# A change to a kernel

A Trainium2 kernel in raw Bass. Each change is traced through the code before it is run; then its result is given, and at the end why.

## The inputs

The reference program's inputs, by name, type and shape:

~~~text
L0_attn_x: float32 [16, 512, 128]
L0_attn_gate_w: float32 [8, 128]
L0_attn_q_w: float32 [128, 128]
L0_attn_k_w: float32 [8, 128, 128]
L0_attn_v_w: float32 [8, 128, 128]
L0_attn_fmq1_w: float32 [16, 16]
L0_attn_fmq2_w: float32 [16, 16]
L0_attn_fmk1_w: float32 [16, 16]
L0_attn_fmk2_w: float32 [16, 16]
L0_attn_norm_w: float32 [16]
L0_attn_o_w: float32 [128, 128]
L0_ffn_lin0_w: float32 [128, 128]
L0_ffn_lin0_b: float32 [128]
L0_ffn_swi1_w1: float32 [128, 128]
L0_ffn_swi1_b1: float32 [128]
L0_ffn_swi1_w2: float32 [128, 128]
L0_ffn_swi1_b2: float32 [128]
L0_ffn_gate_w: float32 [8, 128]
L0_ffn_exp_w1: float32 [8, 128, 128]
L0_ffn_exp_w3: float32 [8, 128, 128]
L0_ffn_exp_w2: float32 [8, 128, 128]
L0_ffn_sh_w1: float32 [128, 256]
L0_ffn_sh_w3: float32 [128, 256]
L0_ffn_sh_w2: float32 [256, 128]
L0_ffn_lin1_w: float32 [128, 128]
L0_ffn_lin1_b: float32 [128]
L0_ffn_swi2_w1: float32 [128, 128]
L0_ffn_swi2_b1: float32 [128]
L0_ffn_swi2_w2: float32 [128, 128]
L0_ffn_swi2_b2: float32 [128]
L0_c: float32 [16, 128]
L0_wmod: float32 [128, 768]
~~~

## The kernel

This version passes the check below. Parts that the changes do not touch are left out, as marked.

~~~python
from contextlib import ExitStack
import concourse.bass as bass
from concourse import mybir
ALU = mybir.AluOpType
ACT = mybir.ActivationFunctionType
AX = mybir.AxisListType
F32 = mybir.dt.float32
F32R = mybir.dt.float32r
BF16 = mybir.dt.bfloat16
U32 = mybir.dt.uint32
I32 = mybir.dt.int32
P = 128
D = 128
NB = 16
S = 512
NT = S // P
TILES = NB * NT
E = 8
TOPA = 2
TOPF = 4
CAP = 256
H = 8
DK = 16
ROW = 2 * D
KV = 3 * P
SUPER = (4, 4, 4, 4)
BLOCKS = tuple(-(-(NT * TOPA * n + E - 1) // 4) * 4 for n in SUPER)
NS = len(SUPER)
B0 = tuple(sum(SUPER[:s]) for s in range(NS + 1))
C0 = tuple(sum(BLOCKS[:s]) for s in range(NS + 1))
# ... lines 31 to 35 left out
LOW = -1.0e30
# ... lines 37 to 42 left out
def adaln_block(nc, x, gate_wT, q_w, k_w, v_wT, fmT, norm_c, o_wT, lin0, lin0_b, s1w1, s1b1, s1w2, s1b2, fgateT,
                ew1, ew3, ew2, shw1, shw3, shw2, lin1, lin1_b, s2w1, s2b1, s2w2, s2b2, cT, wmod, out):
    ctx = ExitStack()
    with ctx:
        def sb(name, shape, dt=F32):
            return ctx.enter_context(nc.sbuf_tensor(name, shape, dt))
        def sem(name):
            return ctx.enter_context(nc.semaphore(name))
# ... lines 51 to 53 left out
        bank = [ctx.enter_context(nc.psum_tensor(f"bank{i}", [P, 512], F32)) for i in range(4)]
        wide = ctx.enter_context(nc.psum_tensor("wide", [P, 4, 512], F32))
        bank += [wide[:, i, :] for i in range(4)]
        PASSES = ((0, 0), (1, 0), (0, 1))
# ... lines 58 to 64 stand in the diff
        column = sb("column", [P, P])
        eslot = sb("eslot", [P, E])
        mods = sb("mods", [P, 6, NB])
        gF = sb("gF", [P, E])
        mat = sb("mat", [P, 6, P])
        bias = sb("bias", [P, 6])
# ... lines 71 to 73 left out
        wslot = sb("wslot", [P, TILES, TOPA])
# ... lines 75 to 81 left out
        def pb(name, shape, dt=F32):
            return pa.enter_context(nc.sbuf_tensor(name, shape, dt))
        kvw = pb("kvw", [P, E * KV])
        kvv = kvw[:, :].rearrange("p (e c) -> p e c", c=KV)
        oT = pb("oT", [P, P])
        gA = pb("gA", [P, E])
        pp = ExitStack()
        def kept(name, shape, dt=F32):
            return pp.enter_context(nc.sbuf_tensor(name, shape, dt))
        gst = kept("gst", [P, 2, NT * TOPA, D])
        NV = NT * H + NT
        var = kept("var", [P, NV])
# ... lines 94 to 96 left out
        work = kept("work", [P, 4, S])
# ... lines 98 to 100 left out
        RT = 4 * NT
        choice = kept("choice", [P, 5, RT, E])
        left, one, equal, picked, ex = (choice[:, i, :, :] for i in range(5))
        top = kept("top", [P, RT])
# ... lines 105 to 108 left out
        tw = [gst[:, i // 2, 4 * (i % 2):4 * (i % 2) + 4, :].rearrange("p a (t e) -> p (a t) e", e=E) for i in range(4)]
# ... lines 110 to 113 left out
        counts = spare[:, 640:640 + 3 * P].rearrange("p (s e t) -> p s e t", s=3, e=E)
# ... lines 115 to 119 left out
        steps128 = tiny[:, 608:608 + NT * max(SUPER)]
        before = wq[:, :, :, :].rearrange("p b e i -> p (b e i)")[:, 0:E * E].rearrange("p (e f) -> p e f", e=E)
# ... lines 122 to 127 stand in the diff
            return ph.enter_context(nc.sbuf_tensor(name, shape, dt))
        zero = early("zero", [P, 1, ZW])
        fm = early("fm", [P, 4, P])
        kw_raw = early("kw_raw", [P, E, P])
        wmod_s = early("wmod_s", [P, 6 * P])
# ... lines 133 to 140 stand in the diff
        cT_s = early("cT_s", [P, NB])
        normc = early("normc", [P, 1])
        sgn = early("sgn", [P, NB])
        xh = early("xh", [P, 2, NT, D])
# ... lines 145 to 163 stand in the diff
        s_mask = sem("masks_made")
        s_zero = sem("zero_made")
        s_z = [sem(f"rows_zeroed{s}") for s in range(NS)]
        s_silu = sem("c_silu")
        s_mod = sem("mod_product")
        s_fold = sem("kq_folded")
# ... lines 170 to 178 left out
        s_qp = sem("q_products")
        s_q1 = sem("q1_copied")
        s_qf = sem("q_features")
        s_lgp = sem("logit_products")
        s_hb = sem("h_turned")
        s_hqh = sem("h_rows_kept")
        s_lg = sem("logits_kept")
        s_qb = sem("q_turned")
        s_hqq = sem("q_rows_kept")
        s_e0 = sem("exponent_in")
        s_e1 = sem("exponent_out")
# ... lines 190 to 201 stand in the diff
        s_lc = sem("linear_turned_copied")
        s_lp = sem("linear_products")
        w1s, w3s, w2s = (hq[:, t:t + (E + SH) // 2, :].rearrange("p t (a c) -> p (t a) c", c=P)
                         for t in range(TILES - 3 * (E + SH) // 2, TILES, (E + SH) // 2))
        s_routed = sem("tiles_routed")
# ... lines 207 to 217 left out
        def norm_stats(dve, link, mean, stats, var, t):
            link(dve.tensor_tensor(mean, stats[:, :, 1], stats[:, :, 4], ALU.add))
            link(dve.tensor_scalar(mean, mean, 0.5, None, ALU.mult))
            link(dve.tensor_tensor(t, stats[:, :, 1], stats[:, :, 4], ALU.subtract))
            link(dve.tensor_tensor(t, t, t, ALU.mult))
# ... lines 223 to 236 stand in the diff
            tiles = tiles_of(B0[s0], B0[s1])
            return [v[:, tiles, :] for v in (tw[0], tw[1], tw[3], tw[2], selp, lg)] + [v[:, tiles] for v in ta]
        count = [0]
        def chained(dve, ins):
# ... lines 241 to 246 stand in the diff
            many = s1 - s0
            chained(dve, dve.tensor_copy(pos.rearrange("p (s t) e -> p s (t e)", s=many), ps[:, :, 0:size * E]))
            chained(dve, dve.tensor_copy(upto.rearrange("p (s t) e -> p s (t e)", s=many),
                                         ps[:, :, size * E:2 * size * E]))
        def bases(dve, s0, s1, part):
            one, two, upto, t, prod, pos, m, kept, row = views(s0, s1)
            size = NT * SUPER[0]
            many, sub = s1 - s0, slice(s0, s1)
            us = upto.rearrange("p (s t) e -> p s t e", s=many)
            ps = pos.rearrange("p (s t) e -> p s t e", s=many)
            cn, sf, nk, ba = counts[:, 0:many], shift[:, 0:many], nblk[:, sub, :], base[:, sub, :]
            if part == 0:
                chained(dve, dve.tensor_tensor(cn, us[:, :, size - 1, :].unsqueeze(3).to_broadcast([P, many, E, size]),
                                               steps128[:, :].unsqueeze(1).unsqueeze(1)
                                               .to_broadcast([P, many, E, size]), ALU.is_gt))
                chained(dve, dve.tensor_reduce(nk, cn, AX.X, ALU.add))
            else:
                chained(dve, dve.tensor_tensor(sf, before[:, :, :].unsqueeze(1).to_broadcast([P, many, E, E]),
                                               nk.unsqueeze(2).to_broadcast([P, many, E, E]), ALU.mult))
                chained(dve, dve.tensor_reduce(ba, sf, AX.X, ALU.add))
                chained(dve, dve.tensor_scalar(ba, ba, float(P), None, ALU.mult))
                chained(dve, dve.tensor_tensor(ps, ps, ba.unsqueeze(2).to_broadcast([P, many, size, E]), ALU.add))
        def indices(dve, s0, s1, s):
            one, two, upto, t, prod, pos, m, kept, row = views(s0, s1)
            chained(dve, dve.tensor_tensor(prod, (one, two)[s], pos, ALU.mult))
            chained(dve, dve.tensor_reduce(row, prod, AX.X, ALU.add))
            chained(dve, dve.tensor_copy(idxs[:, tiles_of(B0[s0], B0[s1]), s], row))
        def segments(dve, s0, s1, part):
            one, two, upto, t, prod, pos, m, kept, row = views(s0, s1)
            many, nb, size, sub = s1 - s0, SUPER[0], NT * SUPER[0], slice(s0, s1)
            se, sg, lm = segend[:, sub], segbeg[:, sub], limit[:, sub]
            if part == 0:
                for s in range(s0, s1):
                    ub = upto[:, size * (s - s0):size * (s - s0 + 1), :].rearrange("p (b i) e -> p b i e", i=NT)
                    chained(dve, dve.tensor_tensor(segend[:, s], ub[:, :, NT - 1, :],
                                                   base[:, s, :].unsqueeze(1).to_broadcast([P, nb, E]), ALU.add))
            elif part == 1:
                chained(dve, dve.tensor_scalar(lm, se, -float(CAP), None, ALU.add))
                chained(dve, dve.tensor_tensor(prod.rearrange("p (b i) e -> p b i e", i=NT),
                                               pos.rearrange("p (b i) e -> p b i e", i=NT),
                                               lm.rearrange("p s b e -> p (s b) e").unsqueeze(2)
                                               .to_broadcast([P, many * nb, NT, E]), ALU.is_ge))
            else:
                chained(dve, dve.tensor_copy(sg[:, :, 0, :], base[:, sub, :]))
                chained(dve, dve.tensor_copy(sg[:, :, 1:nb, :], se[:, :, 0:nb - 1, :]))
        def table(dve, s, part):
# ... lines 293 to 324 left out
            else:
                ps = bank[3][:, 3 * P:3 * P + nk] if s else bank[2][:, 0:nk]
                dve.wait_ge(s_last, s + 1)
                chained(dve, dve.tensor_tensor(erel[:, C0[s] + 1:C0[s + 1]], ps[:, 0:nk - 1],
                                               first[:, C0[s] + 1:C0[s + 1]], ALU.subtract))
# ... lines 330 to 358 stand in the diff
            for n in range(4):
                sp.dma_start(x_all[:, n * q:(n + 1) * q, :], xv[:, n * q:(n + 1) * q, :]).then_inc(s_x[n], 16)
                if n == 0:
                    for dst, src in ((cT_s[:, :], cT), (wmod_s[:, :], wmod), (q_raw[:, :], q_w),
                                     (fm[:, :, :], fmT.rearrange("f k c -> k f c")), (gA[:, :], gate_wT),
                                     (normc[:, :], norm_c), (kw_raw[:, :, :], k_w.rearrange("e k c -> k e c"))):
                        sp.dma_start(dst, src).then_inc(s_w0, 16)
            def zero_rows(s):
                zr = BLOCKS[s] * ROW // ZW
# ... lines 368 to 375 stand in the diff
                sp.dma_start(bias[:, n:n + 1], src).then_inc(s_wts, 16)
            for dst, src in ((oT[:, :], o_wT), (gF[:, :], fgateT), (kvv[:, :, P:2 * P], v_wT.rearrange("e c k -> c e k")),
# ... lines 378 to 380 left out
                             (w1s[:, E:E + SH, :], shw1.rearrange("d (s h) -> d s h", s=SH)),
# ... lines 382 to 388 stand in the diff
        def routing_gpsimd(pool):
            made = [0]
            def link(ins):
                made[0] += 1
                ins.then_inc(s_mask, 1)
                pool.wait_ge(s_mask, made[0])
            pool.memset(zero[:, :, :], 0.0).then_inc(s_zero, 1)
# ... lines 396 to 402 stand in the diff
                                    pattern=[[-DK, H], [0, DK]], channel_multiplier=1))
            link(pool.affine_select(out=hv, in_=hv, compare_op=ALU.is_ge, fill=0.0, base=DK - 1,
# ... lines 405 to 427 left out
            link(pool.memset(ones[:, :], 1.0))
# ... lines 429 to 434 stand in the diff
                                   ALU.subtract).then_inc(s_wl, 1)
            pool.wait_ge(s_z[0], 16)
            pool.wait_ge(s_hqh, SUPER[0])
            pool.wait_ge(s_hqq, SUPER[0])
            pool.wait_ge(s_routed, 1)
# ... lines 440 to 450 stand in the diff
            act.wait_ge(s_w0, 16 * NW0)
            act.activation(cT_s[:, :], cT_s[:, :], ACT.Silu).then_inc(s_silu, 1)
            act.wait_ge(s_fold, 1)
            act.activation(q1T[:, :], bank[6][:, 0:P], ACT.Copy).then_inc(s_wcopy, 1)
            act.activation(q2T[:, :], bank[6][:, P:2 * P], ACT.Copy).then_inc(s_wcopy, 1)
            for e in range(E):
                act.wait_ge(s_fold, 2 + e)
                act.activation(kvv[:, e, 0:P], bank[e % 4][:, 0:P], ACT.Copy)
                act.activation(kvv[:, e, 2 * P:3 * P], bank[e % 4][:, P:2 * P], ACT.Copy).then_inc(s_wcopy, 1)
            def deviation(n, lo, hi):
# ... lines 461 to 471 stand in the diff
                    act.wait_ge(s_xT, i + 1)
                    act.activation(hT[:, u, :], bank[0][:, :], ACT.Identity, bias=mods[:, 0, bass.ds(i, 1)],
# ... lines 474 to 482 left out
                if at:
                    act.wait_ge(s_qb, i)
                    act.activation(hq[:, bass.ds((i - 1) * NT, NT), D:ROW],
                                   bank[7][:, :].rearrange("p (i d) -> p i d", d=D), ACT.Copy).then_inc(s_hqq, 1)
            def split_weights():
                act.wait_ge(s_wts, 16 * NW1)
# ... lines 489 to 512 stand in the diff
            for j in range(6):
                mm = pe.matmul(bank[7][:, j * NB:(j + 1) * NB], wmod_s[:, j * P:(j + 1) * P], cT_s[:, :],
                               start=True, stop=True)
            mm.then_inc(s_mod, 1)
            pe.wait_ge(s_bd, 1)
            mm = pe.matmul(bank[6][:, 0:2 * P], q_raw[:, :], fm[:, 0:2, :].rearrange("p f c -> p (f c)"),
# ... lines 519 to 528 left out
            def step(i, u, at):
# ... lines 530 to 548 left out
                if at < NB:
# ... lines 550 to 552 left out
                    pe.matmul(bank[3 + 2 * u][:, :], q2T[:, :], hT[:, u, :], start=True,
# ... lines 554 to 560 stand in the diff
                    for k in range(NT):
# ... lines 562 to 597 stand in the diff
            def stats_of(b):
                if b % QUARTER == 0:
                    dve.wait_ge(s_x[b // QUARTER], 16)
                for t in range(NT * b, NT * b + NT):
                    dve.bn_stats(stats[:, t, :], x_all[:, t, :]).then_inc(s_ch, 1)
                count[0] += NT
            def norm_of(n, lo, hi):
                tiles = tiles_of(lo, hi)
                dve.wait_ge(s_ch, count[0])
                norm_stats(dve, link, mean[:, tiles], stats[:, tiles, :], ta[0][:, tiles], ta[2][:, tiles])
                dve.sem_inc(s_var, 1)
                dve.wait_ge(s_sq, n)
                newton(dve, link, ta[1][:, tiles], ta[0][:, tiles], rstd[:, tiles], ta[2][:, tiles])
            def bound_gates():
                for j in (2, 5):
                    link(dve.tensor_scalar(sgn[:, :], mods[:, j, :], 0.0, 2.0, ALU.is_ge, ALU.mult))
                    link(dve.tensor_scalar(sgn[:, :], sgn[:, :], -1.0, None, ALU.add))
                    link(dve.tensor_tensor(mods[:, j, :], mods[:, j, :], sgn[:, :], ALU.mult))
                    link(dve.tensor_scalar(mods[:, j, :], mods[:, j, :], 0.25, None, ALU.max))
                    link(dve.tensor_tensor(mods[:, j, :], mods[:, j, :], sgn[:, :], ALU.mult))
            for b in range(QUARTER):
                stats_of(b)
            dve.wait_ge(s_mask, MASKS)
            dve.wait_ge(s_w0, 16 * NW0)
# ... lines 622 to 635 stand in the diff
                    t = b * NT + k
                    ins = dve.tensor_scalar(xh[:, u, k, :], x_all[:, t, :], mean[:, bass.ds(t, 1)],
                                            rstd[:, bass.ds(t, 1)], ALU.subtract, ALU.mult)
                ins.then_inc(s_xh, 1)
            def step(i, u, at):
                if at < NB - 1:
                    normalise(i + 1, 1 - u)
                if at:
                    dve.wait_ge(s_lgp, i)
                    dve.tensor_copy(lg[:, bass.ds((i - 1) * NT, NT), :],
                                    bank[1][:, 0:NT * E].rearrange("p (i e) -> p i e", e=E)).then_inc(s_lg, 1)
                if at < NB:
                    dve.wait_ge(s_q1, i + 1)
# ... lines 649 to 690 stand in the diff
                elif i == COUNT + 1:
                    bases(dve, 0, 1, 0)
                    bases(dve, 0, 1, 1)
# ... lines 694 to 724 stand in the diff
        s_g = [sem("rows_gathered0"), sem("rows_gathered1")]
# ... lines 726 to 758 left out
        def at(step, slot, batches=NB):
# ... lines 760 to 766 left out
        def post_pool(pool, slot):
            for k in range(NT * TOPA):
                b = at(max(k // 2, k - 2) - GATHER, slot)
                if b is not None:
                    u, s = b % 2, sum(b >= x for x in B0[1:])
                    if k == 0:
                        for i in range(2):
# ... lines 774 to 779 stand in the diff
                                            bounds_check=BLOCKS[s] * P - 1, oob_is_err=False).then_inc(s_g[u], 16)
# ... lines 781 to 788 left out
        def post_copies(act, slot):
# ... lines 790 to 798 left out
            if b is not None:
                act.wait_ge(s_fT, b + 1)
                act.activation(jh[:, :], bank[3][:, :], ACT.Identity, bias=mods[:, 3, b:b + 1],
                               scale=mods[:, 4, b:b + 1]).then_inc(s_fh, 1)
# ... lines 803 to 808 stand in the diff
# ... lines 809 to 811 left out
                act.activation(wrow[:, :, :], bank[3][0:E * NT, :].rearrange("q (b t) -> q b t", t=P),
                               ACT.Copy).then_inc(s_wc, 1)
        def post_act(act, slot):
            for half in range(2):
# ... lines 816 to 822 stand in the diff
                    ins.then_inc(s_gw, 1)
# ... lines 824 to 840 left out
        def post_pe(pe, slot):
# ... lines 842 to 872 left out
# ... lines 873 to 878 stand in the diff
# ... lines 879 to 922 left out
                def link(n, ins):
                    ins.then_inc(s_nc, 1)
                    dve.wait_ge(s_nc, CHAIN * b + n)
# ... lines 926 to 941 left out
                def link(n, ins):
                    ins.then_inc(s_rk, 1)
                    dve.wait_ge(s_rk, ROUTE * r + n)
# ... lines 945 to 1024 left out
        def load_weights(sp, b):
            if b % 4 == 0:
                sp.wait_ge(s_cw, 16 * (b // 4 + 1))
            sp.dma_start(rows_of(1 - b % 2, 0, E),
                         cw[b].unsqueeze(0).to_broadcast([P, E * NT, P])).then_inc(s_cb[b % 2], 16)
        ph = ExitStack()
# ... lines 1031 to 1040 stand in the diff
        assert NT * B0[1] >= 16
        oTs = tb("oTs", [P, 2 * P])
        ob = tb("ob", [P, 2, 2, D])
        s_ld = [sem(f"rows_loaded{i}") for i in range(3)]
        s_t = sem("rows_turned")
# ... lines 1046 to 1052 stand in the diff
        s_kx = sem("k_heads_split")
# ... lines 1054 to 1066 left out
            return 0 <= n < NBK
# ... lines 1068 to 1080 stand in the diff
            for n in ITERATIONS:
# ... lines 1082 to 1113 left out
        def attention_scalar(act):
# ... lines 1115 to 1151 left out
            def output_rows(g):
                act.wait_ge(s_ot, g + 1)
                act.wait_ge(s_kt, min(g + 3, PAIRS))
                if g >= 2:
# ... lines 1156 to 1164 stand in the diff
                    keep_outputs(h)
# ... lines 1166 to 1171 left out
                if odd and here(h + 2):
# ... lines 1173 to 1178 stand in the diff
            place = [pe.alloc_register(f"expert{i}") for i in range(4)]
            def turn(g):
# ... lines 1181 to 1215 left out
            def scores(n):
# ... lines 1217 to 1220 left out
                for par in range(2):
                    for p in range(4):
                        r = slice(32 * p, 32 * p + 32)
                        mm = pe.matmul(wide[:, p, par * P:(par + 1) * P], kx[r, n // 2 % 2, par, a * P:(a + 1) * P],
                                       turned[r, n // 2 % 3, 1, a, :], start=True, stop=True)
                mm.then_inc(s_s, 1)
            def last_ends(n):
                for s in range(1, NS):
                    if n == TABLE[s] + 8:
# ... lines 1230 to 1236 stand in the diff
                for step, semaphore in ((0, s_onc), (1, s_yc), (2, s_x2), (9, s_fh), (13, s_sg),
# ... lines 1238 to 1268 left out
            for n in ITERATIONS:
# ... lines 1270 to 1283 left out
                    turn_k(h + 2)
# ... lines 1285 to 1290 stand in the diff
        def attention_vector(dve):
# ... lines 1292 to 1320 left out
            def mask_q(n):
# ... lines 1322 to 1324 left out
                dve.scalar_tensor_tensor(out=qm[:, n % 4, :], in0=column[:, :], scalar=erel[:, n:n + 1],
# ... lines 1326 to 1335 stand in the diff
                if is_block(n + 1):
# ... lines 1337 to 1365 left out
        RING = 3
# ... lines 1367 to 1584 left out
~~~

## The check

Each version is built for the chip and then run in the instruction-level simulator with its race detector on. The run must end, and the outputs must be finite and agree with the reference within bounds. A version can fail by a data race, a semaphore race, a deadlock, NaN or inf, wrong values, a read of memory that it has not written, or a refusal by the build. The simulator fills memory that was never written with NaN and refuses most reads of bytes that still belong to an earlier tile. The race detector takes semaphore waits and drains, with what follows from them, as order. Queue order serves between TensorE's matmuls and transposes, except in the row-tile case below; on another engine it does not order a compute instruction's write after an earlier compute instruction's read, whatever the distance. It also counts as data races, when nothing orders them, two engines on one PSUM bank and 32-partition quadrant, reads included; two matmuls from different row tiles of one tiling mode into one bank and quadrant; and two Pool instructions in which different Q7 cores both read or both write the same 16 partitions, the cores being counted from each operand's start partition. A wait on an engine's compute instruction covers its earlier compute instructions. Most reads of SBUF or PSUM bytes last written under another tensor's name are refused, padding included.

## Change 1, to the kernel above

~~~diff
--- before.py
+++ after.py
@@ -58,7 +58,6 @@
         x_all = sb("x_all", [P, TILES, D])
         hq = sb("hq", [P, TILES, ROW])
         ident = sb("ident", [P, P])
-        identb = sb("identb", [P, P], BF16)
         headm = sb("headm", [P, P])
         parity = sb("parity", [P, 2])
         reach = sb("reach", [P, 2, P])
@@ -122,6 +121,8 @@
         sel127 = logit[:, :, :].rearrange("p t e -> p (t e)")
         slot, first, ends = (wfull[:, :, :].rearrange("q b t -> q (b t)")[:, NBK * i:NBK * i + NBK] for i in range(3))
         which = kept("which", [P, NBK])
+        tri = kept("tri", [P, P], BF16)
+        ones = kept("ones", [P, P], BF16)
         ta = [kept(f"ta{i}", [P, TILES]) for i in range(3)]
         ph = ExitStack()
         def early(name, shape, dt=F32):
@@ -133,8 +134,6 @@
         q_raw = early("q_raw", [P, P])
         q1T = early("q1T", [P, P])
         q2T = early("q2T", [P, P])
-        tri = early("tri", [P, P], BF16)
-        ones = early("ones", [P, P], BF16)
         stats = early("stats", [P, TILES, 6])
         mean = early("mean", [P, TILES])
         rstd = early("rstd", [P, TILES])
@@ -145,19 +144,23 @@
         hT = early("hT", [P, 2, S])
         q1s = early("q1s", [P, 2, S])
         qT = early("qT", [P, 2, S])
-        selb = early("selb", [P, TILES, E], BF16)
-        linT = xh[:, 0, 0:2, :]
-        MASKS = 18 + 2 * NS
+        selb = early("selb", [P, NT * B0[2], E], BF16)
+        selb_late = hq[:, 0, D:ROW].bitcast(BF16).rearrange("p (t e) -> p t e", e=E)
+        linT = work[:, 3, 0:2 * P].rearrange("p (a c) -> p a c", c=P)
+        def chosen(s0, s1):
+            if s0 < 2:
+                return selb[:, NT * B0[s0]:NT * B0[s1], :]
+            return selb_late[:, NT * (B0[s0] - B0[2]):NT * (B0[s1] - B0[2]), :]
+        MASKS = 17 + 2 * NS
         NW0, NW1 = 7, 1 + 6 + 6 + 8
         QUARTER = NB // 4
         assert all(s == SUPER[0] for s in SUPER)
-        NORM = {QUARTER - 1: (2 * QUARTER, 3 * QUARTER), 2 * QUARTER - 1: (3 * QUARTER, NB)}
-        CHOOSE1 = {4: 0, 9: 1, 13: 2, 16: 3}
-        CHOOSE2 = {5: 0, 10: 1, 14: 2}
-        EXPONENT = {6: 0, 11: 1, 15: 2}
-        COUNT = 7
-        TABLE = {1: 4, 2: 18, 3: 32}
-        WEIGHTS = 46
+        NORM = {2: (QUARTER, 2 * QUARTER), 6: (2 * QUARTER, 3 * QUARTER), 10: (3 * QUARTER, NB)}
+        COUNT = 6
+        CHOOSE, COUNTS, BASES, SEGMENTS = 1, (8, 10), 12, 16
+        TABLE = {1: 20, 2: 30, 3: 40}
+        EXPONENT, WEIGHTS = 50, 52
+        LINEAR = 60
         s_x = [sem(f"x_loaded{i}") for i in range(4)]
         s_w0 = sem("routing_weights_loaded")
         s_wts = sem("other_weights_loaded")
@@ -190,12 +193,12 @@
         s_selb = sem("selection_ready")
         s_cnt = sem("counts_ready")
         s_cc0 = sem("counts_copied")
+        s_kc = sem("later_counts_copied")
         s_seg = sem("segment_ends_ready")
         s_last = sem("last_ends_spread")
         s_tab = sem("block_tables_ready")
         s_ws = sem("slot_weights_ready")
         s_lin = sem("linear_kept")
-        s_free = sem("stage_one_left")
         s_wh = sem("weights_high_parts")
         s_wl = sem("weights_low_parts")
         s_lt = sem("linear_turned")
@@ -223,14 +226,6 @@
             link(dve.tensor_scalar(t, t, 0.25, EPS, ALU.mult, ALU.add))
             link(dve.tensor_tensor(var, stats[:, :, 2], stats[:, :, 5], ALU.add))
             link(dve.scalar_tensor_tensor(out=var, in0=var, scalar=1.0 / D, in1=t, op0=ALU.mult, op1=ALU.add))
-        def pick(dve, link, left, first, t, m):
-            n = left.shape[1]
-            link(dve.tensor_reduce(m, left, AX.X, ALU.max))
-            mb = m.unsqueeze(2).to_broadcast([P, n, E])
-            link(dve.tensor_tensor(t, left, mb, ALU.is_equal))
-            link(dve.tensor_tensor(t, t, eslot[:, :].unsqueeze(1).to_broadcast([P, n, E]), ALU.mult))
-            link(dve.tensor_reduce(m, t, AX.X, ALU.max))
-            link(dve.tensor_tensor(first, t, mb, ALU.is_equal))
         def tiles_of(lo, hi):
             return slice(NT * lo, NT * hi)
         def views(s0, s1):
@@ -241,6 +236,32 @@
             count[0] += 1
             ins.then_inc(s_ch, 1)
             dve.wait_ge(s_ch, count[0])
+        def choose(dve, s0, s1, part):
+            one, two, left, t, prod, pos, m, kept, row = views(s0, s1)
+            tiles = tiles_of(B0[s0], B0[s1])
+            n = NT * (B0[s1] - B0[s0])
+            src, best = (pos, one) if part < 3 else (left, two)
+            top = wslot[:, tiles, part // 3 % 2]
+            if part == 0:
+                dve.wait_ge(s_lg, B0[s1])
+            if part in (0, 3):
+                chained(dve, dve.tensor_reduce(top, src, AX.X, ALU.max))
+                chained(dve, dve.tensor_tensor(t, src, top.unsqueeze(2).to_broadcast([P, n, E]), ALU.is_equal))
+            elif part in (1, 4):
+                chained(dve, dve.tensor_tensor(t, t, eslot[:, :].unsqueeze(1).to_broadcast([P, n, E]), ALU.mult))
+                chained(dve, dve.tensor_reduce(m, t, AX.X, ALU.max))
+            elif part in (2, 5):
+                chained(dve, dve.tensor_tensor(best, t, m.unsqueeze(2).to_broadcast([P, n, E]), ALU.is_equal))
+                if part == 2:
+                    chained(dve, dve.scalar_tensor_tensor(out=left, in0=one, scalar=LOW, in1=pos, op0=ALU.mult,
+                                                          op1=ALU.add))
+                else:
+                    chained(dve, dve.tensor_tensor(chosen(s0, s1), one, two, ALU.add))
+                    dve.sem_inc(s_selb, 1)
+            else:
+                chained(dve, dve.tensor_tensor(wslot[:, tiles, 1], wslot[:, tiles, 1], wslot[:, tiles, 0],
+                                               ALU.subtract))
+                dve.sem_inc(s_e0, 1)
         def keep_counts(dve, s0, s1, ps):
             one, two, upto, t, prod, pos, m, kept, row = views(s0, s1)
             size = NT * SUPER[0]
@@ -330,29 +351,70 @@
                 chained(dve, dve.memset(erel[:, C0[s]:C0[s] + 1], -1.0))
                 chained(dve, dve.tensor_scalar(carry[:, cs], erel[:, cs], float(P), None, ALU.is_gt))
                 dve.sem_inc(s_tab, 1)
-        def slot_weights(dve, s0, s1, part):
-            one, two, upto, t, prod, pos, m, kept, row = views(s0, s1)
+        def slot_weights(dve, part):
+            one, two, upto, t, prod, pos, m, kept, row = views(0, NS)
             if part == 0:
-                chained(dve, dve.tensor_tensor(t, t, prod, ALU.mult))
+                dve.wait_ge(s_e1, 1)
+                chained(dve, dve.tensor_scalar(kept, wslot[:, :, 1], 1.0, None, ALU.add))
+                chained(dve, dve.reciprocal(kept, kept))
+            elif part == 3:
+                chained(dve, dve.tensor_tensor(wslot[:, :, 0], m, kept, ALU.mult))
+                chained(dve, dve.tensor_tensor(kept, kept, wslot[:, :, 1], ALU.mult))
+            elif part in (1, 4):
+                chained(dve, dve.tensor_tensor(t, (one, two)[part // 4], prod, ALU.mult))
+            elif part in (2, 5):
+                chained(dve, dve.tensor_reduce(m, t, AX.X, ALU.add))
             else:
-                chained(dve, dve.tensor_tensor(prod, (one, two)[part - 1], t, ALU.mult))
-                chained(dve, dve.tensor_reduce(wslot[:, tiles_of(B0[s0], B0[s1]), part - 1], prod, AX.X, ALU.add))
-                if part == 2:
-                    dve.sem_inc(s_ws, 1)
+                chained(dve, dve.tensor_tensor(wslot[:, :, 1], m, kept, ALU.mult))
+                dve.sem_inc(s_ws, 1)
         def late_tables(dve, n):
-            if n in (-6, -5):
-                bases(dve, 1, NS, n + 6)
+            if n == -6:
+                table(dve, 0, 9)
+                dve.wait_ge(s_cnt, 2)
+                keep_counts(dve, 1, 2, wide[:, 1:2, :])
+            elif n == -5:
+                bases(dve, 1, 2, 0)
+                bases(dve, 1, 2, 1)
             elif n in (-4, -3):
-                indices(dve, 1, NS, n + 4)
+                indices(dve, 1, 2, n + 4)
                 if n == -3:
                     dve.sem_inc(s_routed, 1)
             elif 0 <= n < 3:
-                segments(dve, 1, NS, n)
-            elif WEIGHTS <= n < WEIGHTS + 3:
-                slot_weights(dve, 1, NS, n - WEIGHTS)
+                segments(dve, 1, 2, n)
+            for s in (2, 3):
+                if n == COUNTS[s - 2] + 1:
+                    dve.wait_ge(s_cnt, s + 1)
+                    keep_counts(dve, s, s + 1, bank[3][:, 2 * P:4 * P].unsqueeze(1))
+                    dve.sem_inc(s_kc, 1)
+            if CHOOSE <= n < CHOOSE + 7:
+                choose(dve, 2, NS, n - CHOOSE)
+            elif BASES <= n < BASES + 2:
+                bases(dve, 2, NS, n - BASES)
+            elif BASES + 2 <= n < BASES + 4:
+                indices(dve, 2, NS, n - BASES - 2)
+                if n == BASES + 3:
+                    dve.sem_inc(s_routed, 1)
+            elif SEGMENTS <= n < SEGMENTS + 3:
+                segments(dve, 2, NS, n - SEGMENTS)
+            elif WEIGHTS <= n < WEIGHTS + 7:
+                slot_weights(dve, n - WEIGHTS)
             for s in range(1, NS):
                 if TABLE[s] <= n < TABLE[s] + 10:
                     table(dve, s, n - TABLE[s])
+            if n == LINEAR:
+                dve.wait_ge(s_wts, 16 * NW1)
+                chained(dve, dve.tensor_scalar(oT[:, :], oT[:, :], normc[:, 0:1], None, ALU.mult))
+        def count_group(pe, s, ps):
+            pe.wait_ge(s_selb, min(s, 2) + 1)
+            nt = NT * SUPER[s]
+            flat = chosen(s, s + 1).rearrange("p t e -> p (t e)")
+            for d in range(nt):
+                pe.matmul(ps[:, d * E:nt * E], (ones if d else tri)[:, :], flat[:, 0:(nt - d) * E],
+                          start=(d == 0), stop=(d == nt - 1), skip_group_check=True)
+            for d in range(nt):
+                mm = pe.matmul(ps[:, (nt + d) * E:2 * nt * E], ones[:, :], flat[:, 0:(nt - d) * E],
+                               start=(d == 0), stop=(d == nt - 1), skip_group_check=True)
+            mm.then_inc(s_cnt, 1)
         def routing_sync(sp):
             xv = x.rearrange("b (i p) d -> p (b i) d", p=P)
             q = TILES // 4
@@ -368,8 +430,6 @@
                 sp.dma_start(hs[s].rearrange("(p r) w -> p (r w)", p=P)
                              .rearrange("p (r w) -> p r w", w=ZW),
                              zero[:, :, :].to_broadcast([P, zr, ZW])).then_inc(s_z[s], 16)
-            sp.wait_ge(s_zero, 1)
-            zero_rows(0)
             for n, src in enumerate((lin0, s1w1, s1w2, lin1, s2w1, s2w2)):
                 sp.dma_start(mat[:, n, :], src).then_inc(s_wts, 16)
             for n, src in enumerate((lin0_b, s1b1, s1b2, lin1_b, s2b1, s2b2)):
@@ -382,7 +442,8 @@
                              (w3s[:, E:E + SH, :], shw3.rearrange("d (s h) -> d s h", s=SH)),
                              (w2s[:, E:E + SH, :], shw2.rearrange("(s h) d -> h s d", s=SH))):
                 sp.dma_start(dst, src).then_inc(s_wts, 16)
-            for s in range(1, NS):
+            sp.wait_ge(s_zero, 1)
+            for s in range(NS):
                 zero_rows(s)
             for s in range(NS):
                 sp.wait_ge(s_z[s], 16)
@@ -396,7 +457,6 @@
             link(pool.memset(ident[:, :], 0.0))
             link(pool.affine_select(out=ident[:, :], in_=ident[:, :], compare_op=ALU.not_equal, fill=1.0, base=0,
                                     pattern=[[-1, P]], channel_multiplier=1))
-            link(pool.tensor_copy(identb[:, :], ident[:, :]))
             link(pool.memset(headm[:, :], 1.0))
             hv = headm[:, :].rearrange("p (h d) -> p h d", d=DK)
             link(pool.affine_select(out=hv, in_=hv, compare_op=ALU.is_ge, fill=0.0, base=0,
@@ -429,6 +489,9 @@
             link(pool.iota(eslot[:, :], [[-1, E]], base=E, channel_multiplier=0,
                            allow_small_or_imprecise_dtypes=True))
             assert made[0] == MASKS
+            pool.wait_ge(s_mod, 1)
+            pool.wait_ge(s_fold, 1 + E)
+            pool.memset(vx[:, :, :, :], 0.0).then_inc(s_vx, 1)
             for n, (w, parts) in enumerate(((w1s, w1p), (w3s, w3p), (w2s, w2p))):
                 pool.wait_ge(s_wh, n + 1)
                 pool.tensor_tensor(parts[:, 1, :, :], w[:, :, :], parts[:, 0, :, :],
@@ -440,11 +503,11 @@
             for t in range(NT * SUPER[0]):
                 turn, third = divmod(t, 3)
                 if third == 0:
-                    pool.wait_ge(s_qb, 9 + turn)
+                    pool.wait_ge(s_qb, 8 + turn)
                 elif third == 1:
-                    pool.wait_ge(s_hb, 10 + turn)
+                    pool.wait_ge(s_hb, 9 + turn)
                 else:
-                    pool.wait_ge(s_qp, min(11 + turn, NB))
+                    pool.wait_ge(s_qp, 10 + turn)
                 for k in range(TOPA):
                     scatter(pool, t, k)
         def routing_scalar(act):
@@ -461,11 +524,7 @@
                 act.wait_ge(s_var, n)
                 tiles = tiles_of(lo, hi)
                 act.activation(ta[1][:, tiles], ta[0][:, tiles], ACT.Sqrt).then_inc(s_sq, 1)
-            def exponent(s):
-                tiles = tiles_of(B0[s], B0[s + 1])
-                act.wait_ge(s_e0, s + 1)
-                act.activation(tw[2][:, tiles, :], tw[2][:, tiles, :], ACT.Exp).then_inc(s_e1, 1)
-            deviation(1, 0, 2 * QUARTER)
+            deviation(1, 0, QUARTER)
             act.wait_ge(s_mods, 1)
             def step(i, u, at):
                 if at < NB:
@@ -489,24 +548,13 @@
                 for w, parts in ((w1s, w1p), (w3s, w3p), (w2s, w2p)):
                     act.activation(parts[:, 0, :, :], w[:, :, :], ACT.Copy).then_inc(s_wh, 1)
             for i in range(NB + 1):
-                if i == NB // 2:
+                if i == 3:
                     split_weights()
                 if i == NB - 4:
                     act.wait_ge(s_wl, 3)
                 step(i, i % 2, i)
                 if i in NORM:
                     deviation(2 + list(NORM).index(i), *NORM[i])
-                if i in EXPONENT:
-                    exponent(EXPONENT[i])
-            exponent(NS - 1)
-            act.wait_ge(s_lt, 1)
-            act.activation(linT[:, :, :], bank[3][:, 0:2 * P].rearrange("p (a c) -> p a c", c=P),
-                           ACT.Copy).then_inc(s_lc, 1)
-            act.wait_ge(s_lp, 1)
-            for n, m in enumerate((1, 2, 4, 5)):
-                act.activation(mat[:, m, :], bank[3][:, n * P:(n + 1) * P], ACT.Copy)
-                ins = act.activation(bias[:, m:m + 1], wide[:, 0, n:n + 1], ACT.Identity, bias=bias[:, m:m + 1])
-            ins.then_inc(s_lin, 1)
         def routing_tensor(pe):
             pe.wait_ge(s_w0, 16 * NW0)
             pe.wait_ge(s_silu, 1)
@@ -554,7 +602,7 @@
                               stop=True).then_inc(s_qp, 1)
                 if i == COUNT:
                     pe.wait_ge(s_lg, i)
-                    count(0, bank[1])
+                    count_group(pe, 0, bank[1])
                 if at:
                     pe.wait_ge(s_qf, i)
                     past(pe, s_hqq, i - 1)
@@ -562,36 +610,15 @@
                         mm = pe.transpose(bank[7][:, k * P:(k + 1) * P], qT[:, 1 - u, k * P:(k + 1) * P],
                                           ident[:, :])
                     mm.then_inc(s_qb, 1)
-            def count(s, ps):
-                pe.wait_ge(s_selb, s + 1)
-                nt = NT * SUPER[s]
-                flat = selb[:, NT * B0[s]:NT * B0[s + 1], :].rearrange("p t e -> p (t e)")
-                for d in range(nt):
-                    pe.matmul(ps[:, d * E:nt * E], (ones if d else tri)[:, :], flat[:, 0:(nt - d) * E],
-                              start=(d == 0), stop=(d == nt - 1), skip_group_check=True)
-                for d in range(nt):
-                    mm = pe.matmul(ps[:, (nt + d) * E:2 * nt * E], ones[:, :], flat[:, 0:(nt - d) * E],
-                                   start=(d == 0), stop=(d == nt - 1), skip_group_check=True)
-                mm.then_inc(s_cnt, 1)
             for i in range(NB + 1):
                 step(i, i % 2, i)
+            pe.wait_ge(s_qf, NB)
+            pe.wait_ge(s_seg, 1)
+            pe.matmul(bank[2][:, 0:C0[1]], sel127[:, :], ends[:, 0:C0[1]], start=True, stop=True).then_inc(s_last, 1)
+            count_group(pe, 1, wide[:, 1, :])
             pe.wait_ge(s_hqh, NB)
             pe.wait_ge(s_hqq, NB)
-            pe.wait_ge(s_wts, 16 * NW1)
-            pe.wait_ge(s_qf, NB)
-            pe.transpose(bank[3][:, 0:P], mat[:, 0, :], ident[:, :])
-            pe.transpose(bank[3][:, P:2 * P], mat[:, 3, :], ident[:, :]).then_inc(s_lt, 1)
-            for s in (1, 2):
-                count(s, wide[:, s, :])
-            pe.wait_ge(s_lc, 1)
-            for n, m in enumerate((1, 2, 4, 5)):
-                pe.matmul(bank[3][:, n * P:(n + 1) * P], linT[:, n // 2, :], mat[:, m, :], start=True, stop=True)
-                mm = pe.matmul(wide[:, 0, n:n + 1], mat[:, m, :], bias[:, m // 3 * 3:m // 3 * 3 + 1],
-                               start=True, stop=True)
-            mm.then_inc(s_lp, 1)
-            pe.wait_ge(s_seg, 1)
-            pe.matmul(bank[2][:, 0:C0[1]], sel127[:, :], ends[:, 0:C0[1]], start=True, stop=True).then_inc(s_last, 1)
-            count(3, wide[:, 3, :])
+            pe.wait_ge(s_lg, NB)
         def routing_vector(dve):
             def link(ins):
                 chained(dve, ins)
@@ -622,14 +649,12 @@
             for f in range(4):
                 ins = dve.tensor_tensor(fm[:, f, :], fm[:, f, :], headm[:, :], ALU.mult)
             ins.then_inc(s_bd, 1)
-            for b in range(QUARTER, 2 * QUARTER):
-                stats_of(b)
             dve.wait_ge(s_mod, 1)
             link(dve.tensor_copy(mods[:, :, :], bank[7][:, 0:6 * NB].rearrange("p (j b) -> p j b", b=NB)))
             for j in (1, 4):
                 link(dve.tensor_scalar(mods[:, j, :], mods[:, j, :], 1.0, None, ALU.add))
             dve.sem_inc(s_mods, 1)
-            norm_of(1, 0, 2 * QUARTER)
+            norm_of(1, 0, QUARTER)
             def normalise(b, u):
                 past(dve, s_xT, b - 1)
                 for k in range(NT):
@@ -649,42 +674,29 @@
                     past(dve, s_qb, i - 1)
                     dve.scalar_tensor_tensor(out=qT[:, u, :], in0=bank[3 + 2 * u][:, :], scalar=DK ** -0.5,
                                              in1=q1s[:, u, :], op0=ALU.mult, op1=ALU.mult).then_inc(s_qf, 1)
-            def choose_first(s):
-                one, two, left, t, prod, pos, m, kept, row = views(s, s + 1)
-                dve.wait_ge(s_lg, B0[s + 1])
-                pick(dve, link, pos, one, t, m)
-                link(dve.scalar_tensor_tensor(out=left, in0=one, scalar=LOW, in1=pos, op0=ALU.mult, op1=ALU.add))
-            def choose_second(s):
-                one, two, left, t, prod, pos, m, kept, row = views(s, s + 1)
-                pick(dve, link, left, two, t, m)
-                link(dve.tensor_tensor(left, one, two, ALU.add))
-                link(dve.tensor_copy(selb[:, tiles_of(B0[s], B0[s + 1]), :], left))
-                dve.sem_inc(s_selb, 1)
-                link(dve.tensor_reduce(m, pos, AX.X, ALU.max))
-                link(dve.tensor_tensor(t, pos, m.unsqueeze(2).to_broadcast([P, NT * SUPER[s], E]), ALU.subtract))
-                dve.sem_inc(s_e0, 1)
-            def choice_weights(s):
-                one, two, left, t, prod, pos, m, kept, row = views(s, s + 1)
-                dve.wait_ge(s_e1, s + 1)
-                link(dve.tensor_tensor(t, t, left, ALU.mult))
-                link(dve.tensor_reduce(m, t, AX.X, ALU.add))
-                link(dve.reciprocal(kept, m))
-                link(dve.tensor_tensor(t, t, kept.unsqueeze(2).to_broadcast([P, NT * SUPER[s], E]), ALU.mult))
             normalise(0, 0)
             for i in range(NB + 1):
                 step(i, i % 2, i)
-                if i < 2 * QUARTER:
-                    stats_of(2 * QUARTER + i)
-                if i == 1:
-                    bound_gates()
+                if i < 2:
+                    stats_of(QUARTER + 2 * i)
+                    stats_of(QUARTER + 2 * i + 1)
+                elif 3 <= i < 2 * QUARTER + 3:
+                    stats_of(2 * QUARTER + i - 3)
                 if i in NORM:
                     norm_of(2 + list(NORM).index(i), *NORM[i])
-                if i in CHOOSE1:
-                    choose_first(CHOOSE1[i])
-                if i in CHOOSE2:
-                    choose_second(CHOOSE2[i])
-                if i == COUNT:
-                    choice_weights(0)
+                if i == 3:
+                    bound_gates()
+                    for par in range(2):
+                        link(dve.tensor_reduce(parity[:, par:par + 1],
+                                               headm[:, :].rearrange("p (h r) -> p h r", r=2 * DK)[:, :, par * DK],
+                                               AX.X, ALU.add))
+                elif i == 4:
+                    for part in range(3):
+                        choose(dve, 0, 1, part)
+                elif i == 5:
+                    for part in range(3, 7):
+                        choose(dve, 0, 1, part)
+                elif i == COUNT:
                     dve.wait_ge(s_cnt, 1)
                     keep_counts(dve, 0, 1, bank[1][:, :].unsqueeze(1))
                     dve.sem_inc(s_cc0, 1)
@@ -694,31 +706,24 @@
                     indices(dve, 0, 1, 0)
                     indices(dve, 0, 1, 1)
                     dve.sem_inc(s_routed, 1)
-                elif i == COUNT + 4:
+                elif i == COUNT + 2:
                     for part in range(3):
                         segments(dve, 0, 1, part)
+                elif i == COUNT + 3:
                     for part in range(3):
                         table(dve, 0, part)
                 elif i == COUNT + 5:
+                    for part in range(3, 6):
+                        table(dve, 0, part)
+                elif i == COUNT + 6:
+                    for part in range(6, 9):
+                        table(dve, 0, part)
+                elif i == COUNT + 7:
+                    for part in range(3):
+                        choose(dve, 1, 2, part)
+                elif i == COUNT + 8:
                     for part in range(3, 7):
-                        table(dve, 0, part)
-                    choice_weights(1)
-                elif i == COUNT + 8:
-                    table(dve, 0, 7)
-                    table(dve, 0, 8)
-                    for part in range(3):
-                        slot_weights(dve, 0, 1, part)
-            choose_second(NS - 1)
-            table(dve, 0, 9)
-            choice_weights(2)
-            choice_weights(3)
-            for par in range(2):
-                link(dve.tensor_reduce(parity[:, par:par + 1],
-                                       headm[:, :].rearrange("p (h r) -> p h r", r=2 * DK)[:, :, par * DK],
-                                       AX.X, ALU.add))
-            link(dve.tensor_scalar(oT[:, :], oT[:, :], normc[:, 0:1], None, ALU.mult))
-            dve.wait_ge(s_cnt, NS)
-            keep_counts(dve, 1, NS, wide[:, 1:NS, :])
+                        choose(dve, 1, 2, part)
         ph.close()
         h_all = hq[:, :, D:ROW]
         s_os = [sem("attended_stored0"), sem("attended_stored1")]
@@ -774,6 +779,8 @@
                             pool.wait_ge(s_os[i], 16 * ((C0[s + 1] // 2 + 1 - i) // 2))
                         if b >= 2:
                             pool.wait_ge(s_onT, b - 1)
+                        else:
+                            pool.wait_ge(s_ws, 1)
                     t = b * NT + k // TOPA
                     pool.indirect_dma_start(gst[:, u, k, :], None, orow[s],
                                             bass.IndirectOffsetOnAxis(idxs[:, t, k % TOPA:k % TOPA + 1], 0),
@@ -803,6 +810,8 @@
             b = at(13, slot)
             if b is not None:
                 act.wait_ge(s_w1, b + 1)
+                if b == 0:
+                    act.wait_ge(s_lin, 2)
                 act.activation(js[:, :], bank[3][:, :], ACT.Silu, bias=bias[:, 1:2]).then_inc(s_sg, 1)
             r = group(SPREAD, slot)
             if r is not None:
@@ -816,7 +825,7 @@
                 b = at(half - 10, slot)
                 if b is not None:
                     act.wait_ge(s_g[b % 2], 16 * NT * TOPA * (b // 2 + 1))
-                    act.wait_ge(s_ws, 2)
+                    act.wait_ge(s_ws, 1)
                     for k in range(4 * half, 4 * half + 4):
                         ins = act.activation(gst[:, b % 2, k, :], gst[:, b % 2, k, :], ACT.Copy,
                                              scale=wslot[:, b * NT + k // TOPA, k % TOPA:k % TOPA + 1])
@@ -873,6 +882,8 @@
             b = at(13, slot)
             if b is not None:
                 pe.wait_ge(s_fh, b + 1)
+                if b == 0:
+                    pe.wait_ge(s_lin, 2)
                 if b + 1 < NB:
                     pe.wait_ge(s_x2, b + 2)
                 product(mat[:, 1, :], jh[:, :]).then_inc(s_w1, 1)
@@ -1031,10 +1042,10 @@
         def tb(name, shape, dt=F32):
             return ph.enter_context(nc.sbuf_tensor(name, shape, dt))
         rows = tb("rows", [P, 3, 2, ROW])
+        vx = tb("vx", [P, 6, H, 2 * DK])
         turned = tb("turned", [P, 3, 2, 2, P])
         k1s = tb("k1s", [P, 2, P])
         kx = tb("kx", [P, 2, 2, 2 * P])
-        vx = tb("vx", [P, 6, H, 2 * DK])
         att = tb("att", [P, 2, 4, 2 * P])
         sh = tb("sh", [P, 2, P])
         kf, km, qm, sm = (hq[:, 4 * i:4 * i + 4, 0:D] for i in range(4))
@@ -1046,7 +1057,8 @@
         s_te = sem("turned_copied")
         s_kv = sem("k_v_products")
         s_ve = sem("k1_v_copied")
-        s_vz = sem("zeros_between")
+        s_vz = sem("first_state_zero")
+        s_vx = sem("zeros_between")
         s_kf = sem("k_features")
         s_km = sem("k_features_masked")
         s_kt = sem("k_turned")
@@ -1068,13 +1080,13 @@
         ITERATIONS = range(-6, NBK)
         def attention_gpsimd(pool):
             sent = [NT * TOPA * B0[1]]
-            pool.wait_ge(s_routed, 2)
             def scatters(n):
                 for s in range(1, NS):
                     lo, hi = NT * TOPA * B0[s], NT * TOPA * B0[s + 1]
                     begin, end = max(C0[s - 1] - 6, 0), C0[s] - 14
                     while lo <= sent[0] < hi and (sent[0] - lo) * (end - begin) <= (n - begin) * (hi - lo):
                         if sent[0] == lo:
+                            pool.wait_ge(s_routed, min(s, 2) + 1)
                             pool.wait_ge(s_z[s], 16)
                         scatter(pool, sent[0] // TOPA, sent[0] % TOPA)
                         sent[0] += 1
@@ -1156,9 +1168,24 @@
                     act.wait_ge(s_os[g % 2], 16 * (g // 2))
                 act.activation(ob[:, g % 2, :, :].rearrange("p a d -> p (a d)"), bank[0][:, 2 * P:4 * P],
                                ACT.Copy).then_inc(s_oe, 1)
-            act.wait_ge(s_lin, 1)
-            act.activation(var[:, 0:1], bias[:, 1:2], ACT.Silu)
-            act.wait_ge(s_vz, 1)
+            def linear(n):
+                if n == LINEAR:
+                    act.wait_ge(s_lt, 1)
+                    act.activation(linT[:, :, :], bank[3][:, 0:2 * P].rearrange("p (a c) -> p a c", c=P),
+                                   ACT.Copy).then_inc(s_lc, 1)
+                for step, pair in ((2, (1, 2)), (4, (4, 5))):
+                    if n == LINEAR + step:
+                        act.wait_ge(s_lp, step // 2)
+                        for i, m in enumerate(pair):
+                            act.activation(mat[:, m, :], bank[3][:, i * P:(i + 1) * P], ACT.Copy)
+                            ins = act.activation(bias[:, m:m + 1], bank[3][:, 2 * P + i:2 * P + i + 1], ACT.Identity,
+                                                 bias=bias[:, m:m + 1])
+                        ins.then_inc(s_lin, 1)
+            def exponent(n):
+                if n == EXPONENT:
+                    act.wait_ge(s_e0, 3)
+                    act.activation(wslot[:, :, 1], wslot[:, :, 1], ACT.Exp).then_inc(s_e1, 1)
+            act.wait_ge(s_vx, 1)
             for n in ITERATIONS:
                 h, odd = divmod(n, 2)
                 if odd and here(h):
@@ -1173,6 +1200,8 @@
                     split_heads(h + 2)
                 if odd and here(h):
                     output_rows(h)
+                exponent(n)
+                linear(n)
                 post_copies(act, n)
                 post_act(act, n)
         def attention_tensor(pe):
@@ -1230,7 +1259,34 @@
                         pe.wait_ge(s_seg, s + 1)
                         pe.matmul(bank[3][:, 3 * P:3 * P + BLOCKS[s]], sel127[:, :], ends[:, C0[s]:C0[s + 1]],
                                   start=True, stop=True).then_inc(s_last, 1)
+            def counts(n):
+                for s in (2, 3):
+                    if n == COUNTS[s - 2]:
+                        count_group(pe, s, bank[3][:, 2 * P:4 * P])
+            def linear(n):
+                if n == LINEAR:
+                    pe.wait_ge(s_wts, 16 * NW1)
+                    pe.wait_ge(s_ws, 1)
+                    pe.transpose(bank[3][:, 0:P], mat[:, 0, :], ident[:, :])
+                    pe.transpose(bank[3][:, P:2 * P], mat[:, 3, :], ident[:, :]).then_inc(s_lt, 1)
+                for step, pair in ((2, (1, 2)), (4, (4, 5))):
+                    if n == LINEAR + step:
+                        pe.wait_ge(s_lc, 1)
+                        for i, m in enumerate(pair):
+                            pe.matmul(bank[3][:, i * P:(i + 1) * P], linT[:, m // 3, :], mat[:, m, :], start=True,
+                                      stop=True)
+                            mm = pe.matmul(bank[3][:, 2 * P + i:2 * P + i + 1], mat[:, m, :],
+                                           bias[:, m // 3 * 3:m // 3 * 3 + 1], start=True, stop=True)
+                        mm.then_inc(s_lp, 1)
             def states(g, n):
+                for s in (2, 3):
+                    if n == COUNTS[s - 2] + 2:
+                        pe.wait_ge(s_kc, s - 1)
+                if n == LINEAR + 2:
+                    pe.wait_ge(s_lc, 1)
+                for step in (2, 4):
+                    if n == LINEAR + step + 2:
+                        pe.wait_ge(s_lin, step // 2)
                 for s in range(1, NS):
                     if n == TABLE[s] + 10:
                         pe.wait_ge(s_tab, s + 1)
@@ -1285,6 +1341,8 @@
                 if not odd and here(h + 1):
                     pe.wait_ge(s_sh, h + 2)
                 last_ends(n)
+                counts(n)
+                linear(n)
                 post_pe(pe, n)
                 if is_block(n + 1):
                     carried(n + 1)
@@ -1326,10 +1384,7 @@
                                          in1=turned[:, n // 2 % 3, 1, n % 2, :], op0=ALU.is_lt,
                                          op1=ALU.mult).then_inc(s_qm, 1)
             dve.wait_ge(s_scat[0], 16 * NT * TOPA * SUPER[0])
-            dve.wait_ge(s_cnt, NS)
-            dve.wait_ge(s_lin, 1)
-            dve.memset(sm[:, 3, :], 0.0)
-            dve.memset(vx[:, :, :, :], 0.0).then_inc(s_vz, 1)
+            dve.memset(sm[:, 3, :], 0.0).then_inc(s_vz, 1)
             dve.wait_ge(s_vz, 1)
             for n in ITERATIONS:
                 h, odd = divmod(n, 2)
~~~

### Trace

1. Hunks in order.
 - `identb` goes. `tri` and `ones` move from `early` to `kept`.
 - `selb` shrinks to 32 tiles, and `selb_late` aliases `hq[:, 0, D:ROW]`. `linT` moves into `work`. The schedule constants change (`COUNT = 6`, `LINEAR = 60`).
 - `s_kc` is new and `s_free` goes. `pick` is replaced by `choose`, in seven parts. `slot_weights` gets seven parts, and `late_tables` takes on super 2 and 3 plus the `oT` scaling at `LINEAR`. `count_group` is now shared.
 - Sync: `zero_rows(0)` moves later.
 - Pool: `vx` is zeroed in routing, and the scatter waits are shifted.
 - Scalar: norm quarters change, and the exponent and linear work leave routing.
 - Tensor: the tail is reordered. Vector: new step schedule.
 - Post: added waits on `s_ws` and `s_lin`.
 - Attention: `vx` moves behind `rows`. `scatters`, `linear`, `exponent`, `counts` and `states` gain waits. The vector preamble loses its `s_cnt`, `s_lin` and `vx` lines.

2. Sizes. BLOCKS = -(-(4*2*4+7)//4)*4 = 40 for each super, so C0 = 0, 40, 80, 120, 160. `selb` holds 32*8*2 = 512 bytes. `selb_late` is 128 fp32 viewed as 256 bf16, that is 32 tiles of 8. `chosen(2,4)` spans tiles 0 to 32 and `chosen(3,4)` spans 16 to 32, so the indices fit.

3. Masks: one `link` in Pool (the `identb` copy) is removed and 18 becomes 17. The assertion count agrees.

4. Norm schedule on DVE. Before the loop b = 0..3 are measured. Steps 0 and 1 measure 4,5 and 6,7, and the norm at i = 2 covers 4..7. Step 3 normalises batch 4, so it is ready. Steps 3..6 measure 8..11 and the norm comes at 6; `normalise(8)` runs at step 7. Steps 7..10 measure 12..15 and the norm comes at 10; batch 12 is normalised at step 11. ACT runs `deviation` at the same steps 2, 6 and 10. Does ACT at 2 block DVE? DVE sends `s_var` inside its own step 2, and ACT's step 2, ahead of `deviation`, needs only output of DVE's steps 0 and 1, which precedes it. This closes.

5. Choice of super 0: part 0 at i = 4 waits `s_lg` for 4. The lg copy at step 4 raises it to 4 just before on the same engine. `s_selb` is 1 after i = 5. PE counts at its step 6, after `pe.wait_ge(s_lg, 6)`; DVE's step 6 raises that and then waits `s_cnt` for 1. No cycle shows. Super 1 is chosen at i = 13 and 14 (`s_lg` 8) and raises `s_selb` to 2, and PE's tail counts it. `s_e0` is 1, 2, then 3 at n = 7, and ACT's `exponent` at n = 50 waits 3. These agree.

6. PE tail: `s_seg` 1 is raised at i = COUNT + 2 = 8. The spread goes to bank 2 after `s_qf` 16. DVE's `table(dve, 0, 9)` at n = -6 waits `s_last` 1, then `s_cnt` 2. Both increments lie before attention on PE, so no deadlock arises.

7. Early `vx` clear. The `tb` layout by bytes is rows 3*2*256*4 = 6144, then `vx` 6*8*32*4 = 6144, at 6144..12288 of the region. The early layout is zero 4*ZW, `fm` 2048, `kw_raw` 4096, `wmod_s` 3072. Are those bytes free after the Pool waits? With ZW = 1024, `vx` covers `kw_raw` (6144..10240) and part of `wmod_s` (10240..13312). The waits `s_mod` 1 and `s_fold` 1 + E cover exactly their readers. The line setting ZW is left out, so this cannot be settled for other values; the chosen waits match 1024.

8. `selb` read by PE in the tail: its offset is near the end of the early region, about 33.4 KB, under `oTs`/`ob`. Those are written only after attention products which PE issues later, and PE matmuls complete in program order per the Trainium skill's page "TensorE: Matmul & The Clock Gate". Closed for what is printed.

9. Moved reads in attention. `linT` lies in `work`, `mat` and `bias` are `sb`, `oT` is `pb`, and `tri`/`ones` are now `kept`. The scaling is now in `late_tables` at n == 60:
 `dve.tensor_scalar(oT[:, :], oT[:, :], normc[:, 0:1], None, ALU.mult)`.
 Who holds `normc`? The declaration is `normc = early("normc", [P, 1])`, untouched by the diff. Formerly this read stood at the end of `routing_vector`, before the attention tensors were in use. Are its bytes still its own at n = 60?

10. Its offset: with ZW = 1024, 4096 + 2048 + 4096 + 3072 + 3*512 = 14848. Adding `stats` 1536, `mean` 256, `rstd` 256 and `cT_s` 64 gives 16960. After `ph.close()` the `tb` tensors start at the same base: `rows` to 6144, `vx` to 12288, `turned` 3*2*2*128*4 = 6144 to 18432. So `normc` lies inside `turned`, 4672 bytes in, which is slot 2 (4096..6144). For ZW = 512 the offset is 14912, also in `turned`. For ZW = 2048 it is 21056, in `kx` (19456..23552). Small padding changes none of these.

11. Is the overlapping tensor written before n = 60? `turned` slot `n // 2 % 3` is read by `mask_q` for every block. Slot 2 serves n = 4, 5, 10, 11 and so on up to 58, 59, so it has been filled about ten times. No reload of `normc` is printed; its only DMA is in the `s_w0` group at the start. The DVE read therefore meets bytes last written under `turned`. The loop runs n from -6 to 159, so n = 60 is reached on every schedule.

12. Could a different fault come sooner? The `selb_late` write at n = 5 follows the preamble's `s_scat[0]` wait, so the scatter reads of tile 0 are done. The `COUNTS` groups at 8 and 10 have `s_selb` 3 from n = 6, and `s_kc` guards the bank 3 columns. `s_routed` reaches 3 at n = 15, and Pool waits it at super 2 (begin 34). The turning for h + 3 = 32 also writes slot 2 near n = 60, so an unordered access on the same bytes is not excluded here, but only on top of the certain stale read.

13. Forecast: the riskiest certain fault is `normc` being read at `LINEAR` after its region was handed to the attention tensors. The simulator refuses that read; a race over the same bytes and an unseen ZW are lesser possibilities.

Verdict before the run: it reads memory that it has not written, or goes out of bounds (chance of passing: 4 in 100).

### Result

The version read memory that it had not written, or went out of bounds.

~~~text
RuntimeError: Attempt to read data for sbuf tensor normc (id: 61) accessed memory that's potentially conflicting with
  - turned (line 1043, 
~~~

## Trying a fix

Steps 9 to 11 found it: the message's `normc` is the `early` column read at `n == LINEAR`, and its `turned` is the attention tensor over those bytes. The column must live through the read at `n == LINEAR`, so it can stand in `pb` beside `oT`, which it scales; no other printed `early` name shows this slip.

~~~diff
--- before.py
+++ after.py
@@ -84,4 +84,5 @@
         kvv = kvw[:, :].rearrange("p (e c) -> p e c", c=KV)
         oT = pb("oT", [P, P])
+        normc = pb("normc", [P, 1])
         gA = pb("gA", [P, E])
         pp = ExitStack()
@@ -139,5 +140,4 @@
         rstd = early("rstd", [P, TILES])
         cT_s = early("cT_s", [P, NB])
-        normc = early("normc", [P, 1])
         sgn = early("sgn", [P, NB])
         xh = early("xh", [P, 2, NT, D])
~~~

`normc` keeps its own bytes through n = 60, and DVE has already waited for its load through `s_w0`. The attention phase grows by one padded column, on top of the moved `tri` and `ones`, less `identb`; `vx` keeps its place relative to `kw_raw` and `wmod_s`. Later `early` tensors move down by that padding only. The remaining risks are the unseen space total and a fault hidden behind n = 60, such as in `linear` or the first use of `oT`. Chance of passing: 83 in 100.

The patched version failed with a data race.

~~~text
RaceCondition: Single-core race (core 0)
WRITE(hp) without proper synchronization with prior op READ(vx) which is PE instruction #4223, but this WRITE is only synchronized with PE instructions through #4222.
Prior Instruction I-13850 :  PE Matmult wait:S[scores_masked]>=158 out=[dt.float32@bank2_set+128:[[512, 32], [1, 128]]] in=[dt.float32@att_set+1024:[[2048, 128], [1, 128]], dt.float32@vx_set+256:[[1536, 128], [1, 32]]] start_tensor_calc=False stop_tensor_calc=True tile_size=(128, 32) tile_position=(0, 0) 
Current Instruction I-1409 :  PL TensorTensor wait:S[hidden_high_part]>=2 out=[dt.float32r@hp_set+1536:[[2048, 128], [1, 512]]] in=[dt.float32@hq_set+1152:[[16384, 128], [256, 4], [1, 128]], dt.float32r@hp_set+1024:[[2048, 128], [1, 512]]] op=AluOpType.subtract  update:S[hidden_parts]++1
~~~

### A second try, on top of the first

The first cause held: the `normc` read is gone, and a fault it hid now shows. PE #4223 reads `vx` at element 256, slot 1 of six. The Pool subtraction writes `hp` at 1536 for batch 1, and its waits reach only PE #4222. The change put `vx` directly after `rows`, at bytes 6144 to 12288. If `hp` starts where `rows` did, which is likely, its last 2048 bytes cover `vx` slots 0 and 1; before, they covered `turned`, whose readers end sooner. The unprinted late writers need either waits, or `vx` at another place, such as behind `kx` as before. Only the place is printed. There `xh` and `hT` forbid the clear in routing, so DVE must clear `vx` before attention, after `s_cnt` 2, which follows PE's last reads of both.

~~~diff
--- before.py
+++ after.py
@@ -490,7 +490,4 @@
                            allow_small_or_imprecise_dtypes=True))
             assert made[0] == MASKS
-            pool.wait_ge(s_mod, 1)
-            pool.wait_ge(s_fold, 1 + E)
-            pool.memset(vx[:, :, :, :], 0.0).then_inc(s_vx, 1)
             for n, (w, parts) in enumerate(((w1s, w1p), (w3s, w3p), (w2s, w2p))):
                 pool.wait_ge(s_wh, n + 1)
@@ -1043,8 +1040,8 @@
             return ph.enter_context(nc.sbuf_tensor(name, shape, dt))
         rows = tb("rows", [P, 3, 2, ROW])
-        vx = tb("vx", [P, 6, H, 2 * DK])
         turned = tb("turned", [P, 3, 2, 2, P])
         k1s = tb("k1s", [P, 2, P])
         kx = tb("kx", [P, 2, 2, 2 * P])
+        vx = tb("vx", [P, 6, H, 2 * DK])
         att = tb("att", [P, 2, 4, 2 * P])
         sh = tb("sh", [P, 2, P])
@@ -1385,6 +1382,9 @@
                                          op1=ALU.mult).then_inc(s_qm, 1)
             dve.wait_ge(s_scat[0], 16 * NT * TOPA * SUPER[0])
+            dve.wait_ge(s_cnt, 2)
             dve.memset(sm[:, 3, :], 0.0).then_inc(s_vz, 1)
+            dve.memset(vx[:, :, :, :], 0.0).then_inc(s_vx, 1)
             dve.wait_ge(s_vz, 1)
+            dve.wait_ge(s_vx, 1)
             for n in ITERATIONS:
                 h, odd = divmod(n, 2)
~~~

The attention tensors return to the offsets of the passing kernel, so `hp` no longer meets `vx`. DVE's clear follows PE's last reads of `xh` and `hT`; PE's second count needs only DVE work done in routing, so the wait closes no cycle. ACT still waits `s_vx`. The space total is unchanged. What remains is a later fault in unprinted post work, or an early reader of those bytes that the printed lines do not show. Chance of passing: 80 in 100.

The patched version passed the check.

The patched version, not run on a chip, passed, so the pair of patches cures both faults. It gives up Pool's early clear of `vx` and its overlap with routing; DVE clears it before attention, as in the passing kernel, but after `s_cnt` 2, where that kernel waited for `s_cnt` at NS and for `s_lin`. "return to the offsets of the passing kernel" holds only within the region, whose base moved. Where `hp` starts was a guess at left-out lines. The DVE hunk was never run alone. For `normc`, `kept` would serve too.

## Why change 1 failed

The deciding rule is the check's own: most reads of bytes last written under another tensor's name are refused, and this one is. In the passing kernel the scaling of `oT` stood at the end of `routing_vector`, before `ph.close()` and the reuse. No printed line reloads `normc`. Bytes of its own are a cure and do not merely silence the check. A chip would be harmed (not run): those bytes hold turned rows, so `oT` would be scaled by them and the output would be wrong.

The second fault has another rule: a write must be ordered after every earlier read of its bytes, and among compute instructions queue order gives that only between TensorE's matmuls and transposes. A wait on an engine's compute instruction covers its compute instructions up to the one that signalled, with what the engine had itself waited for by then, and none after it. In the passing kernel `turned` lay behind `rows` and `vx` behind `kx`. The late writers thus met `vx` elsewhere, and their order was enough for what they met. Moving `vx` forward put the last readers under a writer that had not waited for them.

The trace in hindsight. Steps 9 to 11 decided the first fault, and they hold.

Step 6 is false in "`s_seg` 1 is raised at i = COUNT + 2 = 8": only `segments` runs there and it has no such increment. The place is `table`, at i = COUNT + 5 = 11, in lines left out. Step 12 is false in "The `selb_late` write at n = 5": part 5 runs at n = CHOOSE + 5 = 6.

Step 7 looked only at what lay under `vx` before attention, and guessed ZW as 1024. The first try's run reported no race on that early clear; the fault lay at the other end of the life of `vx`, where later tensors reuse its bytes. No step looked there. The possible race in step 12 on the bytes of `normc` goes with the first fault, since the patched version holds that column outside the reused region.

To carry over. When a change moves a read later, past the close of the scope that allocated its operand, check the operand's declaration: add up its byte offset and see which later tensor has been written there. When it moves a tensor within a region, check also who reuses the new bytes afterwards, and whether those writers wait for its last readers.
